# A change to a kernel

A Trainium2 kernel in raw Bass. Each change is traced through the code before it is run; then its result is given, and at the end why.

## The inputs

From the reference program:

~~~python
kernel_name = 'mk_macaron_d1_jaxref_r8_90a7e0'
_drawn_inputs = setup_inputs
def setup_inputs(seed: int=0):
    np.random.seed(seed)
    _w = jnp.asarray
    def _L0_attn_setup():
        import jax, jax.numpy as jnp
        import numpy as np
        N_HEAD = 16
        EPS = 1e-05
        ROPE_BASE = 10000.0
        key = jax.random.key(seed)
        ks = jax.random.split(key, 6)
        B, T, C = (2, 256, 128)
        s = 0.02
        return {'x': jax.random.normal(ks[0], (B, T, C), dtype=jnp.float32), 'wq': jax.random.normal(ks[1], (C, C), dtype=jnp.float32) * s, 'wk': jax.random.normal(ks[2], (C, C), dtype=jnp.float32) * s, 'wv': jax.random.normal(ks[3], (C, C), dtype=jnp.float32) * s, 'wproj': jax.random.normal(ks[4], (C, C), dtype=jnp.float32) * s, 'g_rms': jnp.ones((C // N_HEAD,), dtype=jnp.float32)}
    _L0_attn_in = _L0_attn_setup()
    def _L0_ffn_setup():
        import jax, jax.numpy as jnp
        import numpy as np
        D_MODEL, D_FF, N_EXP = (128, 512, 8)
        key = jax.random.key(seed)
        ks = jax.random.split(key, 8)
        s = lambda fan_in: 1.0 / np.sqrt(fan_in)
        x = jax.random.normal(ks[0], (4, 256, D_MODEL), dtype=jnp.float32)
        Wr = jax.random.uniform(ks[1], (N_EXP, D_MODEL), jnp.float32, -s(D_MODEL), s(D_MODEL))
        br = jax.random.uniform(ks[2], (N_EXP,), jnp.float32, -s(D_MODEL), s(D_MODEL))
        W1 = jax.random.uniform(ks[3], (N_EXP, D_FF, D_MODEL), jnp.float32, -s(D_MODEL), s(D_MODEL))
        b1 = jax.random.uniform(ks[4], (N_EXP, D_FF), jnp.float32, -s(D_MODEL), s(D_MODEL))
        W2 = jax.random.uniform(ks[5], (N_EXP, D_MODEL, D_FF), jnp.float32, -s(D_FF), s(D_FF))
        b2 = jax.random.uniform(ks[6], (N_EXP, D_MODEL), jnp.float32, -s(D_FF), s(D_FF))
        return {'x': x, 'Wr': Wr, 'br': br, 'W1': W1, 'b1': b1, 'W2': W2, 'b2': b2}
    _L0_ffn_in = _L0_ffn_setup()
    _d = {'L0_attn_x': _L0_attn_in['x'], 'L0_attn_wq': _L0_attn_in['wq'], 'L0_attn_wk': _L0_attn_in['wk'], 'L0_attn_wv': _L0_attn_in['wv'], 'L0_attn_wproj': _L0_attn_in['wproj'], 'L0_attn_g_rms': _L0_attn_in['g_rms'], 'L0_ffn_Wr': _L0_ffn_in['Wr'], 'L0_ffn_br': _L0_ffn_in['br'], 'L0_ffn_W1': _L0_ffn_in['W1'], 'L0_ffn_b1': _L0_ffn_in['b1'], 'L0_ffn_W2': _L0_ffn_in['W2'], 'L0_ffn_b2': _L0_ffn_in['b2']}
    _x0 = _d['L0_attn_x']
    _d['L0_attn_x'] = jax.random.normal(jax.random.fold_in(jax.random.key(seed), 1), (16, 256, 128), dtype=_x0.dtype)
    del _x0
    return _d
def setup_inputs(seed=0):
    import zlib
    import numpy as np
    out = dict(_drawn_inputs(seed))
    spreads = {'L0_attn_g_rms': (1.0, 0.6)}
    factors = {'L0_attn_wq': 6.196, 'L0_attn_wk': 8.0, 'L0_attn_wv': 5.443, 'L0_attn_wproj': 5.307}
    for name, (base, spread) in spreads.items():
        noise = np.random.default_rng([zlib.crc32(name.encode()), seed]).standard_normal(out[name].shape)
        drawn = base * np.exp(spread * noise) if base else spread * noise
        out[name] = jnp.asarray(drawn.astype(out[name].dtype))
    for name, factor in factors.items():
        out[name] = (out[name] * factor).astype(out[name].dtype)
    return out
~~~

## The kernel

This version passes the check below. Parts that the changes do not touch are left out, as marked.

~~~python
import concourse.bass as bass
from concourse import mybir
from contextlib import ExitStack
import numpy as np
P = 128
SEQ_TILES = 2
N_SEQ = 16
N_TILES = N_SEQ * SEQ_TILES
T = SEQ_TILES * P
N_HEAD = 16
HD = P // N_HEAD
N_EXP = 8
D_FF = 512
FC = D_FF // P
EPS = 1e-5
S_TILES = N_TILES + N_EXP - 1
CH = 4
N_CHUNK = N_TILES // CH
GH = 4
N_GRP = N_HEAD // GH
R_XS = 8
R_WS = 3
R_YS = 3
LEAD = 5
SPLIT = 3 * HD
R_QK = 8
R_V = 5
MAX_LEAD = 6
QKT_LEAD = 7
FIRST = -18
def program(nc, x, wqkvT, wpT, g_rms, wrT, br, w1T, b1, w2T, b2,
            ident, before, ones, expert_rank, tile_start, rope_cos, rope_sin, out):
    F32, F32R, I32, BF16 = mybir.dt.float32, mybir.dt.float32r, mybir.dt.int32, mybir.dt.bfloat16
    ALU, ACT, AX = mybir.AluOpType, mybir.ActivationFunctionType, mybir.AxisListType.X
    ds = bass.ds
    rows = nc.dram_tensor("rows", [N_TILES * P, 2 * P], F32).ap()
    mid = nc.dram_tensor("mid", [N_TILES * P, P], F32).ap()
# ... lines 38 to 41 left out
    with ctx:
        def sb(name, shape, dt=F32):
            return ctx.enter_context(nc.sbuf_tensor(name, shape, dt))
        def pb(name, shape=(P, 512), dt=F32):
            return ctx.enter_context(nc.psum_tensor(name, list(shape), dt))
        def sem(name):
            return ctx.enter_context(nc.semaphore(name))
        XX = sb("XX", [P, N_TILES, 2 * P])
        X, XN = XX[:, :, 0:P], XX[:, :, P:2 * P]
# ... lines 51 to 58 left out
        I = sb("I", [P, P])
# ... lines 60 to 109 left out
        QkRaw = sb("QkRaw", [P, 2, 2, SEQ_TILES, P])
        Vg = sb("Vg", [P, R_V, SEQ_TILES, N_GRP, GH * 32 + HD + 1])
        Sq = sb("Sq", [P, 2, 2, SEQ_TILES, P])
        Ss = sb("Ss", [P, 2, SEQ_TILES * 2 * N_HEAD])
# ... lines 114 to 118 left out
        HL = sb("HL", [P, 2, 2, SEQ_TILES, N_HEAD, 4, HD], F32R)
        QkT = sb("QkT", [P, R_QK, 2, T], F32R)
        Smax = sb("Smax", [P, 2, SEQ_TILES, P])
        NmaxT = sb("NmaxT", [P, 2, T], F32R)
        Pt = sb("Pt", [P, 2, GH, SEQ_TILES, T])
        YuT = sb("YuT", [P, N_GRP, T])
        Rden = sb("Rden", [P, SEQ_TILES * N_HEAD // 2, 2])
        Yn = sb("Yn", [P, SEQ_TILES, P])
        YnT = sb("YnT", [P, T])
        PS = pb("PS", [P, 8, 512])
# ... lines 129 to 169 left out
        filled7 = sem("filled7")
        emptied7 = sem("emptied7")
        ss_sum = sem("ss_sum")
        ss_ready = sem("ss_ready")
# ... lines 174 to 182 left out
        smax_ready = sem("smax_ready")
        score_ps = sem("score_ps")
        exp_ready = sem("exp_ready")
        rden_ready = sem("rden_ready")
        const_done = sem("const_done")
        block = ctx.enter_context(nc.Block())
        N_ALL = N_SEQ * N_GRP
        END = N_ALL + 9
        def group(m):
            return 0 <= m < N_ALL
        def seq(n, lead):
            b, r = divmod(n + lead, N_GRP)
            return b if r == 0 and 0 <= b < N_SEQ else -1
        use6, use7 = {}, {}
        for n in range(FIRST, END):
            for what, lead in (("yb", -5), ("nmaxT", 2), ("proj", -8)):
                if seq(n, lead) >= 0:
                    use7[what, seq(n, lead)] = len(use7) + 1
            if seq(n, -7) >= 0 or seq(n, 17) >= 0:
                use7["turn", n] = len(use7) + 1
            if group(n - 1) and n % 2 == 0:
                use6["yu", n // 2 - 1] = len(use6) + 1
            for what, lead in (("qkv0", 16), ("qkv1", 14)):
                if seq(n, lead) >= 0:
                    use6[what, seq(n, lead)] = len(use6) + 1
            if group(n + QKT_LEAD):
                use7["qkT", n + QKT_LEAD] = len(use7) + 1
        def count(n, u):
            return len(range(u, n + 1, R_YS))
        @block.sync
        def _(sp):
# ... lines 214 to 224 left out
            for g in range(N_GRP):
                for h in range(GH):
                    at = 2 * GH * HD * (g // 2) + 2 * HD * h + HD * (g % 2)
                    sp.dma_start(Wp[at:at + HD, :], wpT[HD * (GH * g + h):HD * (GH * g + h + 1), :]).then_inc(wp_in, 16)
            def experts(k):
                K0 = k * S_TILES
                for c in range(N_CHUNK):
                    a, b = c * CH, (c + 1) * CH
                    sp.wait_ge(xn_ready, N_CHUNK * k + c + 1)
                    sp.dma_start(row_tiles[:, a:b, :], XX[:, a:b, :]).then_inc(rows_out[c], 16)
                sp.wait_ge(slots_ready, k + 1)
                for t in range(S_TILES):
                    e = sp.value_load(ExpI[0:1, t:t + 1], min_val=0, max_val=N_EXP - 1)
                    if K0 + t >= R_WS:
                        sp.wait_ge(h_ps, K0 + t - R_WS + 1)
                    u = (K0 + t) % R_WS
                    sp.dma_start(Ws[:, u, :], w1T[:, ds(e * D_FF, D_FF)]).then_inc(ws_in[u], 16)
# ... lines 242 to 246 left out
            for b in range(N_SEQ):
                sp.wait_ge(emptied7, use7["nmaxT", b])
                for g in range(N_GRP):
                    sp.dma_start(QkT[SPLIT:P:32, (N_GRP * b + g) % R_QK, 0, :].bitcast(F32),
# ... lines 251 to 255 left out
        def _(pool):
# ... lines 257 to 264 left out
            pool.wait_ge(const_done, 8)
            nc.gpsimd.memset(Vg[:].rearrange("p u t k c -> p (u t k) c")[:, :, 0:GH * 32]
                             .rearrange("p n (h r) -> p n h r", r=32)[:, :, :, HD:HD + 1], 1.0).then_inc(const_done, 1)
            nc.gpsimd.memset(Zero[:], 0.0).then_inc(const_done, 1)
            nc.gpsimd.memset(HL[:, :, 1, :, :, 3, 0:1].rearrange("p u t h d -> p u (t h) d").bitcast(F32), 1.0).then_inc(const_done, 1)
            pool.wait_ge(const_done, 11)
            def experts(k):
                K0 = k * S_TILES
                dst = [mid, out][k]
                def gather(t):
                    n = K0 + t
                    u = n % R_XS
                    if n >= R_XS:
                        pool.wait_ge(xsT_ps, n - R_XS + 1)
                        pool.wait_ge(y_ready, n - R_XS + 1)
                    pool.indirect_dma_start(
                        Xs[:, u, :], None, rows,
                        bass.IndirectOffsetOnAxis(ap=TokI[:, t:t + 1], axis=0),
                        bounds_check=N_TILES * P - 1, oob_is_err=False).then_inc(xs_in[u], 16)
                def scatter(t):
                    n = K0 + t
                    u = n % R_YS
                    pool.wait_ge(y_ready, n + 1)
                    pool.indirect_dma_start(
                        dst, bass.IndirectOffsetOnAxis(ap=TokI[:, t:t + 1], axis=0),
                        Ys[:, u, :], None,
                        bounds_check=N_TILES * P - 1, oob_is_err=False).then_inc(y_out[u], 16)
                pool.wait_ge(tok_ready, k + 1)
                for c in range(N_CHUNK):
                    pool.wait_ge(rows_out[c], 16 * (k + 1))
                for t in range(S_TILES + LEAD):
                    if t < S_TILES:
                        gather(t)
                    if t >= LEAD:
                        scatter(t - LEAD)
            def ids(k):
                wide = [P, N_TILES, S_TILES]
                pool.wait_ge(at_tile, k + 1)
                if k:
                    pool.wait_ge(tok_ps, k)
                nc.gpsimd.tensor_tensor(Ids[:, :, 0, :], AtTile[:],
                                        FromEnd[:].unsqueeze(2).to_broadcast(wide), ALU.mult).then_inc(ids_ready, 1)
                nc.gpsimd.tensor_scalar(Ids[:, :, 1, :], AtTile[:], Row[:, 0:1], None, ALU.mult).then_inc(ids_ready, 1)
# ... lines 308 to 321 left out
                swapped = RotB[:, :, tt, :].rearrange("p q (h d) -> p q h d", d=HD)
                for a, c in ((0, half), (half, 0)):
                    last = nc.gpsimd.tensor_tensor(swapped[:, :, :, a:a + half], heads[:, :, :, c:c + half],
                                                   RopeB[:, tt, :, a:a + half].unsqueeze(2).to_broadcast([P, 2, N_HEAD, half]),
                                                   ALU.mult)
                last.then_inc(rot_terms, 1)
                pool.wait_ge(rot_terms, 2 * b + tt + 1)
                nc.gpsimd.tensor_tensor(Rot[:, u, :, tt, :], Rot[:, u, :, tt, :], RotB[:, :, tt, :], ALU.add).then_inc(rot_ready, 1)
            def split(b):
                u = b % 2
                pool.wait_ge(rn_ready, b + 1)
                if b >= 2:
                    pool.wait_ge(filled7, use7["qkT", N_GRP * (b - 2) + N_GRP - 1])
                n = SEQ_TILES * N_HEAD
                for qk, slots in ((0, slice(0, 3, 2)), (1, slice(0, 2))):
                    hl = HL[:, u, qk].rearrange("p t h s d -> p (t h) s d")
                    last = nc.gpsimd.tensor_tensor(hl[:, :, slots, :],
                                                   Rn[:, u, n * qk:n * qk + n].unsqueeze(2).to_broadcast([P, n, 2, HD]),
                                                   Zero[:].unsqueeze(1).unsqueeze(1).to_broadcast([P, n, 2, HD]), ALU.add)
                last.then_inc(hi_ready, 1)
                pool.wait_ge(hi_ready, b + 1)
                for qk, lo in ((0, 1), (1, 2)):
                    hl = HL[:, u, qk].rearrange("p t h s d -> p (t h) s d")
                    last = nc.gpsimd.tensor_tensor(hl[:, :, lo, :], Rn[:, u, n * qk:n * qk + n],
                                                   hl[:, :, 0, :].bitcast(F32), ALU.subtract)
                last.then_inc(hl_ready, 1)
            for n in range(FIRST, END):
                if seq(n, 16) >= 0:
                    rope(seq(n, 16), 0)
                if seq(n, 11) >= 0:
                    split(seq(n, 11))
                if seq(n, 14) >= 0:
                    rope(seq(n, 14), 1)
            ids(1)
            experts(1)
        @block.tensor
        def _(pe):
            pe.wait_ge(route_in, 16 * 7)
            def transpose_chunk(c, base):
                n = base + c
                pe.wait_ge(xn_ready, n + 1)
                if n >= 2:
                    pe.wait_ge(xnT_ready, n - 1)
                for u in range(CH):
                    last = nc.tensor.transpose(PS[:, c % 2, u * P:(u + 1) * P], XN[:, CH * c + u, :], I[:])
                last.then_inc(xnT_ps, 1)
            def route(k):
                base = N_CHUNK * k
                for c in range(N_CHUNK + 1):
                    if c < N_CHUNK:
                        transpose_chunk(c, base)
                    if c >= 1:
                        pe.wait_ge(xnT_ready, base + c)
                        for u in range(CH):
                            j = CH * (c - 1) + u
                            last = nc.tensor.matmul(PS[:, 2, j * N_EXP:(j + 1) * N_EXP],
                                                    XnT[:, (c - 1) % 2, u * P:(u + 1) * P], Wr[:],
                                                    start=True, stop=True)
                        last.then_inc(logits_ps, 1)
                pe.wait_ge(totals_ready, k + 1)
                tot = Seen[:, N_TILES - 1, :]
                nc.tensor.matmul(PS[:, 3, 0:N_EXP], Before[:], tot, start=True, stop=True)
                nc.tensor.matmul(PS[:, 3, N_EXP:2 * N_EXP], Ones[:], tot, start=True, stop=True).then_inc(counts_ps, 1)
            def invert(k):
                pe.wait_ge(ids_ready, 2 * k + 2)
                pe.wait_ge(at_col, k + 1)
                for j in range(N_TILES):
                    last = nc.tensor.matmul(PS[:, 3, 0:2 * S_TILES], AtCol[:, j, :],
                                            Ids[:, j, :, :].rearrange("p a t -> p (a t)"),
                                            start=(j == 0), stop=(j == N_TILES - 1))
                last.then_inc(tok_ps, 1)
            def experts(k):
                K0 = k * S_TILES
                def x_transpose(t):
                    n = K0 + t
                    pe.wait_ge(xs_in[n % R_XS], 16 * (n // R_XS + 1))
                    if n >= 2:
                        pe.wait_ge(xsT_ready, n - 1)
                    nc.tensor.transpose(PS[:, n % 2, 0:P], Xs[:, n % R_XS, P:2 * P], I[:]).then_inc(xsT_ps, 1)
                def up(t):
                    n = K0 + t
                    pe.wait_ge(xsT_ready, n + 1)
                    pe.wait_ge(ws_in[n % R_WS], 16 * (n // R_WS + 1))
                    if n >= 2:
                        pe.wait_ge(hA_ready, n - 1)
                        pe.wait_ge(hB_ready, n - 1)
                    for c in range(FC):
                        last = nc.tensor.matmul(PS[:, 2 + 2 * (n % 2) + c // 2, (c % 2) * P:(c % 2 + 1) * P],
                                                Ws[:, n % R_WS, c * P:(c + 1) * P], XsT[:, n % 2, :],
                                                start=True, stop=True)
                    last.then_inc(h_ps, 1)
                def down(t):
                    n = K0 + t
                    e = pe.value_load(ExpI[0:1, t:t + 1], min_val=0, max_val=N_EXP - 1)
                    pe.wait_ge(hA_ready, n + 1)
                    pe.wait_ge(hB_ready, n + 1)
                    if n >= 2:
                        pe.wait_ge(y_ready, n - 1)
                    for c in range(FC):
                        last = nc.tensor.matmul(PS[:, 6 + n % 2, 0:P], HsT[:, n % 2, c, :],
                                                W2[:, ds(e * D_FF + c * P, P)], start=(c == 0), stop=(c == FC - 1))
                    last.then_inc(y_ps, 1)
                pe.wait_ge(slots_ready, k + 1)
                x_transpose(0)
                for t in range(S_TILES + 1):
                    if t < S_TILES:
                        up(t)
                    if t + 1 < S_TILES:
                        x_transpose(t + 1)
                    if t >= 1:
                        down(t - 1)
            pe.wait_ge(w_in, 16 * 7)
            nc.tensor.transpose(PS[:, 4, 0:N_EXP * FC], B1rows[:], I[0:N_EXP * FC, 0:N_EXP * FC]).then_inc(b1_ps, 1)
            route(0)
            invert(0)
            experts(0)
            def project_qkv(b, tt):
                if tt == 0:
                    pe.wait_ge(emptied7, use7["turn", N_GRP * b - 17])
                if use6[f"qkv{tt}", b] > 1:
                    pe.wait_ge(emptied6, use6[f"qkv{tt}", b] - 1)
                nc.tensor.matmul(PS[:, 6, 0:3 * P], XnT[:, b % 2, tt * P:(tt + 1) * P], Wqkv[:],
                                 start=True, stop=True).then_inc(filled6, 1)
            def qk_transpose(m):
                b, g = divmod(m, N_GRP)
                u = b % 2
                heads = slice(GH * g, GH * (g + 1))
                if g == 0:
                    pe.wait_ge(hl_ready, b + 1)
                before7 = [k for k, v in use7.items() if v == use7["qkT", m] - 1]
                if before7 and before7[0][0] != "qkT":
                    pe.wait_ge(emptied7, use7["qkT", m] - 1)
                for qk in range(2):
                    for tt in range(SEQ_TILES):
                        v = HL[:, u, qk, tt, heads].bitcast(F32).rearrange("p h s d -> p (h s d)")
                        last = nc.tensor.transpose(PS[:, 7, qk * T + tt * P:qk * T + (tt + 1) * P], v, I[:])
                last.then_inc(filled7, 1)
            def max_scores(m, pair):
                if pair == 0:
                    pe.wait_ge(emptied7, use7["qkT", m])
                if m or pair:
                    pe.wait_ge(smax_ready, 2 * m + pair)
                for tt in range(SEQ_TILES):
                    for h in (2 * pair, 2 * pair + 1):
                        rows = slice(32 * h, 32 * h + SPLIT)
                        last = nc.tensor.matmul(PS[:, h % 2, tt * T:(tt + 1) * T],
                                                QkT[rows, m % R_QK, 0, tt * P:(tt + 1) * P],
                                                QkT[rows, m % R_QK, 1, :], start=True, stop=True)
                last.then_inc(smax_ps, 1)
            def max_transpose(b):
                pe.wait_ge(smax_ready, 2 * N_GRP * (b + 1))
                if not group(N_GRP * b - 2 + MAX_LEAD):
                    pe.wait_ge(emptied7, use7["nmaxT", b] - 1)
                for tt in range(SEQ_TILES):
                    last = nc.tensor.transpose(PS[:, 7, tt * P:(tt + 1) * P], Smax[:, b % 2, tt, :], I[:])
                last.then_inc(filled7, 1)
            def scores(m):
                b, g = divmod(m, N_GRP)
                pe.wait_ge(max_in[m % R_QK], 16 * (m // R_QK + 1))
                if m:
                    pe.wait_ge(exp_ready, 2 * m)
                for c in range(SEQ_TILES):
                    for h in range(GH):
                        rows = slice(32 * h, 32 * h + SPLIT + 1)
                        last = nc.tensor.matmul(PS[:, 2 + h, c * T:(c + 1) * T],
                                                QkT[rows, m % R_QK, 1, c * P:(c + 1) * P],
                                                QkT[rows, m % R_QK, 0, :], start=True, stop=True)
                last.then_inc(score_ps, 1)
            def values(m):
                b, g = divmod(m, N_GRP)
                if m == N_ALL - 1:
                        pe.wait_ge(exp_ready, 2 * m + 2)
                if m % 2 == 0 and use6["yu", m // 2] > 1:
                    pe.wait_ge(emptied6, use6["yu", m // 2] - 1)
                weights = Vg[:, b % R_V].rearrange("p t k c -> p t (k c)")
                for c in range(SEQ_TILES):
                    for h in range(GH):
                        at = (GH * 32 + HD + 1) * g + 32 * h - (HD + 1) * (g % 2)
                        last = nc.tensor.matmul(PS[32 * h:32 * h + 32, 6, 0:T], weights[:, c, at:at + 32], Pt[:, m % 2, h, c, :],
                                                start=(m % 2 == 0 and c == 0), stop=(m % 2 == 1 and c == SEQ_TILES - 1))
                if m % 2 == 1:
                    last.then_inc(filled6, 1)
            def y_transpose(b):
                pe.wait_ge(emptied6, use6["yu", 2 * b + 1])
                for tt in range(SEQ_TILES):
                    for p in range(2):
                        at = (2 * tt + p) * P
                        last = nc.tensor.transpose(PS[:, 7, at:at + P], YuT[:, (2 * b + p) % N_GRP, tt * P:(tt + 1) * P], I[:])
                last.then_inc(filled7, 1)
            def turn(n):
                b, c = seq(n, -7), seq(n, 17)
                if b >= 0:
                    pe.wait_ge(emptied7, use7["yb", b])
                    for tt in range(SEQ_TILES):
                        last = nc.tensor.transpose(PS[:, 7, tt * P:(tt + 1) * P], Yn[:, tt, :], I[:])
                if c >= 0:
                    pe.wait_ge(xn_seq, c + 1)
                    for tt in range(SEQ_TILES):
                        last = nc.tensor.transpose(PS[:, 7, T + tt * P:T + (tt + 1) * P], XN[:, SEQ_TILES * c + tt, :], I[:])
                last.then_inc(filled7, 1)
            def project(b):
                pe.wait_ge(emptied7, use7["turn", N_GRP * b + 7])
                for tt in range(SEQ_TILES):
                    last = nc.tensor.matmul(PS[:, 7, tt * P:(tt + 1) * P], YnT[:, tt * P:(tt + 1) * P], Wp[:],
                                            start=True, stop=True)
                last.then_inc(filled7, 1)
            pe.wait_ge(wp_in, 16 * N_HEAD)
            for n in range(FIRST, END):
                if group(n):
                    scores(n)
                if group(n + MAX_LEAD):
                    max_scores(n + MAX_LEAD, 0)
                elif n % N_GRP != 3 and ("yb", seq(n, -5)) in use7:
                    pe.wait_ge(emptied7, use7["yb", seq(n, -5)] - 1)
                if seq(n, -5) >= 0:
                    y_transpose(seq(n, -5))
                if seq(n, 2) >= 0:
                    max_transpose(seq(n, 2))
                if seq(n, -8) >= 0:
                    project(seq(n, -8))
                if ("turn", n) in use7:
                    turn(n)
                if group(n - 1):
                    values(n - 1)
                if group(n + MAX_LEAD):
                    max_scores(n + MAX_LEAD, 1)
                if group(n + QKT_LEAD):
                    qk_transpose(n + QKT_LEAD)
                if seq(n, 16) >= 0:
                    project_qkv(seq(n, 16), 0)
                if seq(n, 14) >= 0:
                    project_qkv(seq(n, 14), 1)
            route(1)
            invert(1)
            experts(1)
        @block.scalar
        def _(act):
            def copy(dst, src):
                return nc.scalar.activation(dst, src, ACT.Copy)
            def deviation(f):
                act.wait_ge(ln_var, f + 1)
                nc.scalar.activation(Std[:], Var[:], ACT.Sqrt).then_inc(ln_std, 1)
            def transposed(k):
                for c in range(N_CHUNK):
                    act.wait_ge(xnT_ps, k * N_CHUNK + c + 1)
                    if c >= 2:
                        act.wait_ge(logits_ps, k * N_CHUNK + c - 1)
                    copy(XnT[:, c % 2, :], PS[:, c % 2, :]).then_inc(xnT_ready, 1)
            def experts(k):
                K0 = k * S_TILES
                def x_evacuate(t):
                    n = K0 + t
                    act.wait_ge(xsT_ps, n + 1)
                    if n >= 2:
                        act.wait_ge(h_ps, n - 1)
                    copy(XsT[:, n % 2, :], PS[:, n % 2, 0:P]).then_inc(xsT_ready, 1)
                def relu(t):
                    n = K0 + t
                    act.wait_ge(h_ps, n + 1)
                    act.wait_ge(bs_ready, n + 1)
                    if n >= 2:
                        act.wait_ge(y_ps, n - 1)
                    for c in range(2):
                        last = nc.scalar.activation(HsT[:, n % 2, c, :], PS[:, 2 + 2 * (n % 2), c * P:(c + 1) * P],
                                                    ACT.Relu, bias=Bs[:, n % 2, c:c + 1])
                    last.then_inc(hA_ready, 1)
                x_evacuate(0)
                for t in range(S_TILES):
                    relu(t)
                    if t + 1 < S_TILES:
                        x_evacuate(t + 1)
            act.wait_ge(b1_ps, 1)
            copy(B1T[:], PS[:, 4, 0:N_EXP * FC]).then_inc(b1_ready, 1)
            deviation(0)
            transposed(0)
            experts(0)
            deviation(1)
            def exps(m, pair):
                if pair == 0:
                    act.wait_ge(score_ps, m + 1)
                nc.scalar.activation(Pt[:, m % 2, 2 * pair:2 * pair + 2, :, :].rearrange("p h c t -> p (h c t)"),
                                     PS[:, 2 + 2 * pair:4 + 2 * pair, :].rearrange("p h t -> p (h t)"),
                                     ACT.Exp, bias=1.0).then_inc(exp_ready, 1)
            def yu_copy(j):
                b = j // 2
                act.wait_ge(filled6, use6["yu", j])
                if b >= 2:
                    act.wait_ge(filled7, use7["yb", b - 2])
                copy(YuT[:, j % N_GRP, :], PS[:, 6, 0:T]).then_inc(emptied6, 1)
            def max_copy(b):
                act.wait_ge(filled7, use7["nmaxT", b])
                if b >= 2:
                    act.wait_ge(score_ps, N_GRP * (b - 1))
                nc.scalar.activation(NmaxT[:, b % 2, :], PS[:, 7, 0:T], ACT.Copy, bias=-1.0, scale=-1.0).then_inc(emptied7, 1)
            def turn_copy(n):
                b, c = seq(n, -7), seq(n, 17)
                act.wait_ge(filled7, use7["turn", n])
                if b >= 0:
                    last = copy(YnT[:], PS[:, 7, 0:T])
                if c >= 0:
                    if c >= 2:
                        act.wait_ge(filled6, use6["qkv1", c - 2])
                    last = copy(XnT[:, c % 2, 0:T], PS[:, 7, T:2 * T])
                last.then_inc(emptied7, 1)
            def qkv_copy(b, tt):
                act.wait_ge(filled6, use6[f"qkv{tt}", b])
                if b >= 2:
                    act.wait_ge(rot_ready, 2 * (b - 2) + tt + 1)
                if b >= R_V:
                    act.wait_ge(filled6, use6["yu", 2 * (b - R_V) + 1])
                if b >= 2:
                    act.wait_ge(ss_ready, b - 1)
                qk = PS[:, 6, 0:2 * P].rearrange("p (q d) -> p q d", q=2)
                nc.scalar.activation(Sq[:, b % 2, :, tt, :], qk, ACT.Square)
                copy(QkRaw[:, b % 2, :, tt, :], qk)
                copy(Vg[:, b % R_V, tt, :, 0:GH * 32].rearrange("p k (h r) -> p k h r", r=32)[:, :, :, 0:HD],
                     PS[:, 6, 2 * P:3 * P].rearrange("p (k h d) -> p k h d", k=N_GRP, d=HD)).then_inc(emptied6, 1)
            def qkT_copy(m):
                act.wait_ge(filled7, use7["qkT", m])
                if m >= R_QK:
                    act.wait_ge(score_ps, m - R_QK + 1)
                copy(QkT[:, m % R_QK].rearrange("p q t -> p (q t)"), PS[:, 7, :]).then_inc(emptied7, 1)
            def inverse_root(b):
                u = b % 2
                act.wait_ge(ss_ready, b + 1)
                if b >= 2:
                    act.wait_ge(rn_ready, b - 1)
                nc.scalar.activation(Rr[:, u], Ss[:, u], ACT.Ln).then_inc(ln_ready, 1)
                act.wait_ge(ln_ready, b + 1)
                nc.scalar.activation(Rr[:, u], Rr[:, u], ACT.Exp, scale=-0.5).then_inc(rr_ready, 1)
            nc.scalar.preload_act_table_set("natural_log_exp_and_others")
            for n in range(FIRST, END):
                if group(n):
                    exps(n, 0)
                if seq(n, 2) >= 0:
                    max_copy(seq(n, 2))
                if ("turn", n) in use7:
                    turn_copy(n)
                if group(n):
                    exps(n, 1)
                if group(n - 1) and n % 2 == 0:
                    yu_copy(n // 2 - 1)
                if group(n + QKT_LEAD):
                    qkT_copy(n + QKT_LEAD)
                if seq(n, 12) >= 0:
                    inverse_root(seq(n, 12))
                if seq(n, 16) >= 0:
                    qkv_copy(seq(n, 16), 0)
                if seq(n, 14) >= 0:
                    qkv_copy(seq(n, 14), 1)
            deviation(2)
            transposed(1)
            experts(1)
        @block.vector
        def _(dve):
            def link(ins):
                links[0] += 1
                ins.then_inc(step_done, 1)
                dve.wait_ge(step_done, links[0])
            links = [0]
            tt_, ts_ = nc.vector.tensor_tensor, nc.vector.tensor_scalar
            def stats(first, count):
                for j in range(first, first + count):
                    last = nc.vector.bn_stats(St[:, j, :], X[:, j, :])
                last.then_inc(stats_done, 1)
            def layernorm(f):
                dve.wait_ge(stats_done, [N_CHUNK, 2 * N_CHUNK, 2 * N_CHUNK + N_SEQ][f])
                tt_(Mean[:], St[:, :, 1], St[:, :, 4], ALU.add)
                tt_(Dm[:], St[:, :, 1], St[:, :, 4], ALU.subtract)
                link(tt_(Var[:], St[:, :, 2], St[:, :, 5], ALU.add))
                ts_(Mean[:], Mean[:], 0.5, None, ALU.mult)
                link(tt_(Dm[:], Dm[:], Dm[:], ALU.mult))
                link(nc.vector.scalar_tensor_tensor(out=Var[:], in0=Dm[:], scalar=P / 4.0, in1=Var[:],
                                                    op0=ALU.mult, op1=ALU.add))
                ts_(Var[:], Var[:], 1.0 / P, EPS, ALU.mult, ALU.add).then_inc(ln_var, 1)
                dve.wait_ge(ln_std, f + 1)
                link(nc.vector.reciprocal(Rstd[:], Std[:]))
                if f == 1:
                    return
                for c in range(N_CHUNK):
                    for j in range(CH * c, CH * (c + 1)):
                        last = ts_(XN[:, j, :], X[:, j, :], Mean[:, j:j + 1], Rstd[:, j:j + 1],
                                   ALU.subtract, ALU.mult)
                    last.then_inc(xn_ready, 1)
            def route(k):
                shape = [P, N_TILES, N_EXP]
                over_tiles = lambda a: a.unsqueeze(1).to_broadcast(shape)
                over_experts = lambda a: a.unsqueeze(2).to_broadcast(shape)
                dve.wait_ge(logits_ps, N_CHUNK * (k + 1))
                logits = PS[:, 2, 0:N_TILES * N_EXP].rearrange("p (j e) -> p j e", e=N_EXP)
                link(tt_(Lg[:], logits, over_tiles(Br[:]), ALU.add))
                link(nc.vector.tensor_reduce(Mx[:], Lg[:], AX, ALU.max))
                link(tt_(Hot[:], Lg[:], over_experts(Mx[:]), ALU.is_ge))
                link(tt_(Lg[:], Hot[:], over_tiles(Rank[:]), ALU.mult))
                link(nc.vector.tensor_reduce(Mx[:], Lg[:], AX, ALU.max))
                link(tt_(Hot[:], over_tiles(Rank[:]), over_experts(Mx[:]), ALU.is_equal))
                for e in range(N_EXP):
                    last = nc.vector.tensor_tensor_scan(Seen[:, :, e], OneCol[:], Hot[:, :, e], 0.0, ALU.mult, ALU.add)
                last.then_inc(totals_ready, 1)
                dve.wait_ge(counts_ps, k + 1)
                link(ts_(PadI[:], PS[:, 3, N_EXP:2 * N_EXP], float(P - 1), None, ALU.add))
                shift = P.bit_length() - 1
                link(ts_(PadI[:], PadI[:], shift, shift, ALU.logical_shift_right, ALU.logical_shift_left))
                link(nc.vector.tensor_copy(Pad[:], PadI[:]))
                link(nc.vector.tensor_tensor_scan(End[:], OneCol[:, 0:N_EXP], Pad[:], 0.0, ALU.mult, ALU.add))
                link(tt_(Base[:], End[:], Pad[:], ALU.subtract))
                link(tt_(Base[:], Base[:], PS[:, 3, 0:N_EXP], ALU.add))
                link(tt_(Seen[:], Seen[:], over_tiles(Base[:]), ALU.add))
                link(tt_(Seen[:], Seen[:], Hot[:], ALU.mult))
                link(nc.vector.tensor_reduce(SlotF[:], Seen[:], AX, ALU.add))
                link(ts_(SlotI[:], SlotF[:], -1.0, None, ALU.add))
                ts_(Mod[:], SlotI[:], P - 1, None, ALU.bitwise_and)
                link(ts_(Div[:], SlotI[:], P.bit_length() - 1, None, ALU.logical_shift_right))
                nc.vector.tensor_copy(ModF[:], Mod[:])
                dve.wait_ge(const_done, 11)
                link(nc.vector.tensor_copy(DivF[:], Div[:]))
                if k:
                    dve.wait_ge(ids_ready, 2 * k)
                wide = [P, N_TILES, S_TILES]
                tt_(AtTile[:], TileCol[:].unsqueeze(1).to_broadcast(wide),
                    DivF[:].unsqueeze(2).to_broadcast(wide), ALU.is_equal).then_inc(at_tile, 1)
                for j in range(N_TILES):
                    last = ts_(AtCol[:, j, :], Col[:], ModF[:, j:j + 1], None, ALU.is_equal)
                last.then_inc(at_col, 1)
                shape_t = [1, S_TILES, N_EXP]
                link(tt_(ExpC[:], End[0:1, :].unsqueeze(1).to_broadcast(shape_t),
                         Start[:].unsqueeze(2).to_broadcast(shape_t), ALU.is_le))
                link(nc.vector.tensor_reduce(ExpF[:], ExpC[:], AX, ALU.add))
                ts_(ExpI[:], ExpF[:], float(N_EXP - 1), None, ALU.min).then_inc(slots_ready, 1)
                dve.wait_ge(tok_ps, k + 1)
                link(nc.vector.tensor_copy(TokLo[:], PS[:, 3, S_TILES:2 * S_TILES]))
                link(nc.vector.scalar_tensor_tensor(out=TokF[:], in0=PS[:, 3, 0:S_TILES], scalar=-float(P), in1=TokLo[:],
                                                    op0=ALU.mult, op1=ALU.add))
                if k:
                    for u in range(R_YS):
                        dve.wait_ge(y_out[u], 16 * count(k * S_TILES - 1, u))
                ts_(TokI[:], TokF[:], float(N_TILES * P), None, ALU.add).then_inc(tok_ready, 1)
            def experts(k):
                K0 = k * S_TILES
                def load(t):
                    n = K0 + t
                    e = dve.value_load(ExpI[0:1, t:t + 1], min_val=0, max_val=N_EXP - 1)
                    if n >= 2:
                        dve.wait_ge(hA_ready, n - 1)
                        dve.wait_ge(hB_ready, n - 1)
                    nc.vector.tensor_copy(Bs[:, n % 2, :], B1T[:, ds(e * FC, FC)]).then_inc(bs_ready, 1)
                    dve.wait_ge(xs_in[n % R_XS], 16 * (n // R_XS + 1))
                    xs = Xs[:, n % R_XS, 0:P]
                    tt_(xs, xs, B2[:, ds(e * P, P)], ALU.add).then_inc(xb_ready, 1)
                def relu(t):
                    n = K0 + t
                    dve.wait_ge(h_ps, n + 1)
                    dve.wait_ge(bs_ready, n + 1)
                    if n >= 2:
                        dve.wait_ge(y_ps, n - 1)
                    for c in range(2, FC):
                        last = ts_(HsT[:, n % 2, c, :], PS[:, 3 + 2 * (n % 2), (c - 2) * P:(c - 1) * P],
                                   Bs[:, n % 2, c:c + 1], 0.0, ALU.add, ALU.max)
                    last.then_inc(hB_ready, 1)
                def output(t):
                    n = K0 + t
                    dve.wait_ge(y_ps, n + 1)
                    dve.wait_ge(xb_ready, n + 1)
                    if n >= R_YS:
                        dve.wait_ge(y_out[n % R_YS], 16 * count(n - 1, n % R_YS))
                    nc.vector.scalar_tensor_tensor(out=Ys[:, n % R_YS, :], in0=PS[:, 6 + n % 2, 0:P], scalar=0.5,
                                                   in1=Xs[:, n % R_XS, 0:P],
                                                   op0=ALU.mult, op1=ALU.add).then_inc(y_ready, 1)
                load(0)
                for t in range(S_TILES + 1):
                    if t < S_TILES:
                        relu(t)
                    if t + 1 < S_TILES:
                        load(t + 1)
                    if t >= 1:
                        output(t - 1)
            def reload():
                for c in range(N_CHUNK):
                    dve.wait_ge(mid_in[c], 16)
                    stats(CH * c, CH)
            link(nc.vector.memset(OneCol[:], 1.0))
            for c in range(N_CHUNK):
                dve.wait_ge(x_in[c], 16)
                stats(CH * c, CH)
            layernorm(0)
            dve.wait_ge(w_in, 16 * 7)
            ts_(B2[:], B2[:], 0.5, None, ALU.mult).then_inc(b2_ready, 1)
            dve.wait_ge(b2_ready, 1)
            dve.wait_ge(b1_ready, 1)
            dve.wait_ge(route_in, 16 * 7)
            route(0)
            experts(0)
            half = HD // 2
            for qk in range(2):
                scale = HD ** -0.5 if qk == 0 else 1.0
                for a, c in ((0, half), (half, 0)):
                    wide = [P, SEQ_TILES, half]
                    g_same = G8[:, a:a + half].unsqueeze(1).to_broadcast(wide)
                    g_swap = G8[:, c:c + half].unsqueeze(1).to_broadcast(wide)
                    nc.vector.scalar_tensor_tensor(out=RopeA[:, :, qk, a:a + half], in0=Cos[:, :, a:a + half],
# ... lines 822 to 828 left out
            def xn(b):
                for j in range(SEQ_TILES * b, SEQ_TILES * (b + 1)):
                    last = ts_(XN[:, j, :], X[:, j, :], Mean[:, j:j + 1], Rstd[:, j:j + 1],
                               ALU.subtract, ALU.mult)
                last.then_inc(xn_seq, 1)
            def sums(b):
                u = b % 2
                dve.wait_ge(emptied6, use6["qkv1", b])
                if b >= 2:
                    dve.wait_ge(rr_ready, b - 1)
                nc.vector.tensor_reduce(Ss[:, u], Sq[:, u].rearrange("p q t (h d) -> p (q t h) d", d=HD),
                                        AX, ALU.add).then_inc(ss_sum, 1)
                dve.wait_ge(ss_sum, b + 1)
                ts_(Ss[:, u], Ss[:, u], 1.0 / HD, EPS, ALU.mult, ALU.add).then_inc(ss_ready, 1)
            def normalise(b):
                u = b % 2
                dve.wait_ge(rr_ready, b + 1)
                dve.wait_ge(rot_ready, SEQ_TILES * (b + 1))
                if b >= 2:
                    dve.wait_ge(hl_ready, b - 1)
                n = SEQ_TILES * 2 * N_HEAD
                tt_(Rn[:, u], Rot[:, u].rearrange("p q t (h d) -> p (q t h) d", d=HD),
                    Rr[:, u].unsqueeze(2).to_broadcast([P, n, HD]), ALU.mult).then_inc(rn_ready, 1)
            def maxima(m, pair):
                b, g = divmod(m, N_GRP)
                dve.wait_ge(smax_ps, 2 * m + pair + 1)
                if b >= 2:
                    dve.wait_ge(filled7, use7["nmaxT", b - 2])
                at = 64 * pair + g
                nc.vector.tensor_reduce(Smax[:, b % 2, :, at:at + 33:32].rearrange("p t h -> p h t"),
                                        PS[:, 0:2, :].rearrange("p h (t s) -> p h t s", s=T),
                                        AX, ALU.max).then_inc(smax_ready, 1)
            def y_normalise(b):
                dve.wait_ge(filled7, use7["yb", b])
                yb = PS[:, 7, :].rearrange("p (n r) -> p n r", r=32)[:, :, 0:2 * (HD + 1)].rearrange("p n (j r) -> p n j r", j=2)
                nc.vector.reciprocal(Rden[:], yb[:, :, :, HD]).then_inc(rden_ready, 1)
                dve.wait_ge(rden_ready, b + 1)
                if b >= 1:
                    dve.wait_ge(filled7, use7["turn", N_GRP * (b - 1) + 7])
                tt_(Yn[:].rearrange("p t (n j d) -> p (t n) j d", j=2, d=HD), yb[:, :, :, 0:HD],
                    Rden[:].unsqueeze(3).to_broadcast([P, SEQ_TILES * N_HEAD // 2, 2, HD]), ALU.mult)\
                    .then_inc(emptied7, 1)
            def residual(b):
                dve.wait_ge(filled7, use7["proj", b])
                xs = X[:, SEQ_TILES * b:SEQ_TILES * (b + 1), :]
                tt_(xs, PS[:, 7, 0:T].rearrange("p (t d) -> p t d", d=P), xs, ALU.add).then_inc(emptied7, 1)
                dve.wait_ge(emptied7, use7["proj", b])
                stats(SEQ_TILES * b, SEQ_TILES)
            for n in range(FIRST, END):
                if group(n + MAX_LEAD):
                    maxima(n + MAX_LEAD, 0)
                if seq(n, -5) >= 0:
                    y_normalise(seq(n, -5))
                if seq(n, -8) >= 0:
                    residual(seq(n, -8))
                if group(n + MAX_LEAD):
                    maxima(n + MAX_LEAD, 1)
                if seq(n, 18) >= 0:
                    xn(seq(n, 18))
# ... lines 888 to 894 left out
def kernel(**inputs):
    import concourse.bacc as bacc
    from concourse.bass_utils import run_bass_kernel_spmd
    def lay(a):
        return np.ascontiguousarray(a)
# ... lines 900 to 902 left out
    def bf16(v):
        import ml_dtypes
        return v.astype(ml_dtypes.bfloat16).astype(np.float32).reshape(SEQ_TILES, P, HD // 2).transpose(1, 0, 2)
    cos, sin = bf16(np.cos(freqs)), bf16(np.sin(freqs))
    row = np.arange(P)
    arrays = {
# ... lines 909 to 921 left out
        "expert_rank": np.tile(N_EXP - np.arange(N_EXP, dtype=np.float32), (P, 1)),
# ... lines 923 to 927 left out
    args = [nc.dram_tensor(n, v.shape, mybir.dt.from_np(v.dtype), kind="ExternalInput").ap() for n, v in arrays.items()]
    out = nc.dram_tensor("out", (N_TILES * P, P), mybir.dt.float32, kind="ExternalOutput").ap()
# ... lines 930 to 933 left out
~~~

## The check

Each version is built for the chip and then run in the instruction-level simulator with its race detector on. The run must end, and the outputs must be finite and agree with the reference within bounds. A version can fail by a data race, a semaphore race, a deadlock, NaN or inf, wrong values, a read of memory that it has not written, or a refusal by the build. The simulator fills memory that was never written with NaN and refuses most reads of bytes that still belong to an earlier tile.

## Change 1, to the kernel above

~~~diff
--- before.py
+++ after.py
@@ -479,7 +479,7 @@
                 b, g = divmod(m, N_GRP)
                 pe.wait_ge(max_in[m % R_QK], 16 * (m // R_QK + 1))
                 if m:
-                    pe.wait_ge(exp_ready, 2 * m)
+                    pe.wait_ge(exp_ready, m)
                 for c in range(SEQ_TILES):
                     for h in range(GH):
                         rows = slice(32 * h, 32 * h + SPLIT + 1)
@@ -490,7 +490,7 @@
             def values(m):
                 b, g = divmod(m, N_GRP)
                 if m == N_ALL - 1:
-                        pe.wait_ge(exp_ready, 2 * m + 2)
+                        pe.wait_ge(exp_ready, m + 1)
                 if m % 2 == 0 and use6["yu", m // 2] > 1:
                     pe.wait_ge(emptied6, use6["yu", m // 2] - 1)
                 weights = Vg[:, b % R_V].rearrange("p t k c -> p t (k c)")
@@ -511,7 +511,7 @@
             def turn(n):
                 b, c = seq(n, -7), seq(n, 17)
                 if b >= 0:
-                    pe.wait_ge(emptied7, use7["yb", b])
+                    pe.wait_ge(emptied7, use7["yb", b] if group(n + MAX_LEAD) else use7["turn", n] - 1)
                     for tt in range(SEQ_TILES):
                         last = nc.tensor.transpose(PS[:, 7, tt * P:(tt + 1) * P], Yn[:, tt, :], I[:])
                 if c >= 0:
@@ -596,11 +596,10 @@
             transposed(0)
             experts(0)
             deviation(1)
-            def exps(m, pair):
-                if pair == 0:
-                    act.wait_ge(score_ps, m + 1)
-                nc.scalar.activation(Pt[:, m % 2, 2 * pair:2 * pair + 2, :, :].rearrange("p h c t -> p (h c t)"),
-                                     PS[:, 2 + 2 * pair:4 + 2 * pair, :].rearrange("p h t -> p (h t)"),
+            def exps(m):
+                act.wait_ge(score_ps, m + 1)
+                nc.scalar.activation(Pt[:, m % 2].rearrange("p h c t -> p (h c t)"),
+                                     PS[:, 2:2 + GH, :].rearrange("p h t -> p (h t)"),
                                      ACT.Exp, bias=1.0).then_inc(exp_ready, 1)
             def yu_copy(j):
                 b = j // 2
@@ -652,13 +651,11 @@
             nc.scalar.preload_act_table_set("natural_log_exp_and_others")
             for n in range(FIRST, END):
                 if group(n):
-                    exps(n, 0)
+                    exps(n)
                 if seq(n, 2) >= 0:
                     max_copy(seq(n, 2))
                 if ("turn", n) in use7:
                     turn_copy(n)
-                if group(n):
-                    exps(n, 1)
                 if group(n - 1) and n % 2 == 0:
                     yu_copy(n // 2 - 1)
                 if group(n + QKT_LEAD):
~~~

### Trace

1. The hunks in order.
 - `scores(m)`: the wait on `exp_ready` goes from 2m to m. It guards PSUM banks 2 to 5 and `Pt`.
 - `values(63)`: the wait goes from 128 to 64.
 - `turn(n)`: the `emptied7` threshold becomes `use7["turn", n] - 1` when `group(n + MAX_LEAD)` is false. Bank 7 and `Yn` are concerned.
 - `exps`: two activations of two banks each become one over banks 2 to 5, writing all of `Pt[:, m % 2]`, with one increment.
 - Scalar loop: `exps(n, 1)`, which stood after `max_copy` and `turn_copy`, goes away.

2. Counts. Each m in 0..63 now increments `exp_ready` once, so `exps(m)` brings it to m+1.
 - `scores(1)` waits for 1, `scores(30)` for 30 and `scores(63)` for 63. Each means that the previous exponential is complete, so banks 2..5 are free.
 - `scores(0)` has no wait; the earlier `experts(0)` use of those banks was already followed by other waits, and this hunk leaves that alone.
 - Only the scalar engine increments the semaphore, and its queue is strict FIFO. No other printed line waits on it.

3. Does `values` still see finished weights? `values(n-1)` follows `scores(n)` on the tensor queue. That call waited for `exp_ready` >= n, which is `exps(n-1)`. For m = 63, at n = 64, no `scores` runs, and `pe.wait_ge(exp_ready, m + 1)` asks for 64, the final value. Both halves of the slot are covered by the one instruction.

4. Can the wider activation overwrite `Pt` too early? `exps(m)` writes slot m%2, last read by `values(m-2)`, issued at n = m-1. `act.wait_ge(score_ps, m + 1)` is met by the last matmul of `scores(m)`, issued after it. The Trainium skill (TensorE page) states that matmuls complete in program order. For m = 2, `values(0)` is issued at n = 1 and `scores(2)` at n = 2, so the order holds.

5. Operands. `PS[:, 2:2 + GH, :]` is [128, 4, 512], 2048 fp32 per partition. `Pt[:, m % 2]` is [128, 4, 2, 256], also 2048. Element (h, c, t) comes from bank 2+h, column 256c+t, exactly where `scores` puts it. The ScalarE page's PSUM free limit is 4K elements and the advanced-details page allows one instruction to read several banks. The output is SBUF fp32, and no new space is taken.

6. The removed `exps(n, 1)` carried an indirect order: `scores(n+1)` used to imply that `max_copy` and `turn_copy` of iteration n were complete. Now it implies only what precedes `exps(n)`. Which bank 7 access leaned on that? The `use7` order per n is one of proj (n%4=0), yb (1), nmaxT (2), turn (3), then qkT(n+7) for n in -7..56.

7. Main range, n in -6..57. `max_scores(n+6, 0)` waits for `use7["qkT", n+6]`, the transpose issued at n-1, so the yb, nmaxT, proj or turn of iteration n has bank 7 to itself. The qkT that follows waits for its predecessor when that is not a qkT.
 - n = -4 has no special use: qkT(3) follows qkT(2), and `max_scores(2, 0)` waited for qkT(2).
 - n = 55: turn for b = 12 follows qkT(61), waited by `max_scores(61, 0)`. Its own wait on yb 12 covers `Yn`.

8. Prologue. Turns at -17, -13, -9: `project_qkv(0, 0)` at -16 waits for turn -17, and `project_qkv(1, 0)` at -12 waits for turn -13. qkT(0) at -7 waits for turn -9. No exponential was involved.

9. Tail, where `max_scores` has stopped. The uses are:
 - 57 yb13
 - 58 nmaxT15
 - 59 turn (b=13)
 - 60 proj13
 - 61 yb14
 - 63 turn (b=14)
 - 64 proj14
 - 65 yb15
 - 67 turn (b=15)
 - 68 proj15

 At 58, `group(64)` is false and `max_transpose(15)` waits for nmaxT-1, which is yb13. At 59 a wait on yb13 alone would let the transpose meet `max_copy(15)` in bank 7. The new threshold, turn-1, is nmaxT15, and that orders them. It also implies yb13, so `Yn` is complete.

10. Remaining tail. Proj13 waits for turn 59. At 61 the `elif` waits for yb14-1 = proj13. Turn 63 waits for yb14, proj14 for turn 63, and yb15 for proj14. Turn 67 waits for yb15 and proj15 for turn 67. Every use is preceded by the emptying of the one before, so `emptied7`, incremented by both vector and scalar engines, still rises in one fixed sequence. A threshold cannot be met by a different increment.

11. Could the new wait hang? Turn 59 needs `max_copy(15)`, at scalar iteration 58. That needs the transpose of n = 58 and `exps(58)`, both fed by tensor work before turn 59. The scalar engine meets no wait there on turn 59, so there is no cycle. In general `exps(n)` comes first in its iteration, where `exps(n, 0)` already stood.

12. Did bank 6 lean on the removed increment? `values(m)` with even m waits for `use6["yu", m // 2] - 1`; for m = 2 that is the last use made through n = 2. `project_qkv` waits for its own number minus one, and `y_transpose(b)` for yu 2b+1. All are direct.

13. SBUF buffers touched by the copies.
 - `NmaxT` is overwritten after `score_ps` >= 4(b-1). The DMA side waits for nmaxT on `emptied7`.
 - `YnT`: `turn_copy` waits for the turn, issued after the previous `project`.
 - `XnT` waits for qkv1 of c-2, and `project_qkv(b, 0)` for the turn of c.
 - `QkT`: `max_scores` waits for its copy, `qkT_copy` for `score_ps`.
 - `YuT` waits for yb of b-2.

 None passes through the removed call. Sync's remaining DMA lines and part of `rope` are left out and are not judged.

14. After the loop, `values(63)` has waited for `exps(63)`, so `route(1)` and `experts(1)` meet free banks 2 to 5. The riskiest new overlap is turn 59 against `max_copy(15)` in bank 7, closed by `use7["turn", n] - 1`. Counts, slots and shapes agree; the forecast is a pass.

Verdict before the run: it passes the check (chance of passing: 94 in 100).

### Result

The version passed the check. It also gave the right result on a Trainium2 chip.

## Why change 1 passed

A near version failed with a data race:

~~~text
PsumBankConflict: PSUM bank conflict (core 0): PE WRITE(PS) and the earlier Activation READ(PS) both use PSUM bank 7, partitions 0-31, and nothing orders them: the earlier instruction is Activation instruction #452 and engine PE is only synchronized with Activation instructions through #451.
Prior Instruction I-10381 : ACT Activation wait:S[score_ps]>=56 out=[dt.float32r@NmaxT_set+256:[[512, 128], [1, 256]]] in=[dt.float32@PS_set+3584:[[4096, 128], [1, 256]], -1, -1, 0] func=ActivationFunctionType.Copy  update:S[emptied7]++1
[cut]
~~~

From that version to this one:

~~~diff
--- before.py
+++ after.py
@@ -512,5 +512,5 @@
                 b, c = seq(n, -7), seq(n, 17)
                 if b >= 0:
-                    pe.wait_ge(emptied7, use7["yb", b])
+                    pe.wait_ge(emptied7, use7["yb", b] if group(n + MAX_LEAD) else use7["turn", n] - 1)
                     for tt in range(SEQ_TILES):
                         last = nc.tensor.transpose(PS[:, 7, tt * P:(tt + 1) * P], Yn[:, tt, :], I[:])
~~~

The risk is the order that the removed `exps(n, 1)` supplied. It was issued after `max_copy` and `turn_copy`, and `scores(m)` waited for `2 * m`, so `scores(59)` implied that the bank 7 copies of iteration 58 were complete. With one increment per group, issued first, `exp_ready` at 59 proves only `exps(58)`.

Up to n = 57, `max_scores(n + MAX_LEAD, 0)` waits for the last `qkT` copy. At n = 58 it no longer runs. `max_transpose(15)` fills bank 7, and at n = 59 `turn` writes the same columns `0:T`. A wait on `use7["yb", 13]` does not cover the copy between them. The new threshold `use7["turn", n] - 1` is `use7["nmaxT", 15]`, which `max_copy(15)` increments.

The near version kept the old wait. Its message names the Activation read of `PS_set+3584` (7 × 512, bank 7) into `NmaxT_set+256` (slot 1), waiting `score_ps` >= 56 = 4 × 14, so b = 15. PE was synchronised only through #451, likely `exps(58)`. The PE write is not identified further; likely it is the transpose in `turn(59)`.

The deciding rule, that two engines on one PSUM bank and quadrant need an order, comes from the message and the PSUM page.

The trace in hindsight. The forecast was right. Step 9 decided it: the uses at 57, 58 and 59 are yb13, nmaxT15 and the turn for b = 13, and the recount agrees. Step 6 correctly found the order lost with `exps(n, 1)`. The near version's message confirms the pair that step 9 predicted for a wait on yb13 alone. The simulator and chip runs settle that the four-bank activation of step 5 is accepted and correct. Step 13 leaves sync's remaining DMA lines and part of `rope` unjudged because they are left out; the simulator run reported no race there.

To carry over. When two activations that bracket other copies are merged into one, find which later writes took their order from the second increment. Check especially the last iterations, where another stage's wait has stopped being issued.
